# A change to a kernel

A Trainium2 kernel in raw Bass. Each change is traced through the code before it is run; then its result is given, and at the end why.

## The kernel

This version passes the check below. Parts that the changes do not touch are left out, as marked.

~~~python
from contextlib import ExitStack
import concourse.bass as bass
from concourse import mybir
P = 128
F32 = mybir.dt.float32
BF16 = mybir.dt.bfloat16
I32 = mybir.dt.int32
U32 = mybir.dt.uint32
U8 = mybir.dt.uint8
ALU = mybir.AluOpType
ACT = mybir.ActivationFunctionType
AX = mybir.AxisListType.X
EPS = 1e-5
# ... lines 14 to 20 stand in the diff
        sem = self.nc.alloc_semaphore(name=name)
        self.stage_sems.append(sem)
        return sem
# ... lines 24 to 28 left out
    def end_stage(self):
        clear(self, self.stage_sems + self.pool_dma_sems)
        for sem in self.stage_sems:
            self.nc.release_semaphore(sem)
        self.stage_sems = []
        self.pool_dma_used = 0
def rest(k, eng, sem, value):
    eng.wait_ge(sem, value)
def hold(k, eng, sem, value):
    eng.wait_ge(sem, value)
    eng.sem_inc(k.s_seen, 1)
def prime(k, eng, sems):
    for sem in sems:
        eng.dma_start(k.primed[k.n_primed:k.n_primed + 1], k.zero[0:1, 0:16]).then_inc(sem, 16)
        k.n_primed += 1
class Chain:
    def __init__(self, eng, sem, k=None, first=0, wait=rest):
        self.eng, self.sem, self.k, self.n, self.first, self.wait = eng, sem, k, 0, first, wait
    def __call__(self, ins):
        self.n += 1
        ins.then_inc(self.sem, 1)
        self.wait(self.k, self.eng, self.sem, self.first + self.n)
class LayerNorm:
    def __init__(self, k, sb):
        self.k = k
        self.s_step, self.s_var, self.s_std = (k.sem(n) for n in ("ln_step", "ln_var", "ln_std"))
        self.stats, self.mv, self.rstd = sb("ln_stats", [P, 6], F32), sb("ln_mv", [P, 2], F32), sb("ln_rstd", [P, 2], F32)
    def rows(self, v, t, x, out):
        k, rstd = self.k, self.rstd
        link = Chain(v, self.s_step, k, 3 * t, hold)
        link(v.bn_stats(self.stats[:], x))
        v.bn_aggr(self.mv[:], self.stats[:]).then_inc(self.s_var, 1)
        rest(k, v, self.s_std, t + 1)
        link(v.reciprocal(rstd[:, 1:2], rstd[:, 0:1]))
        link(v.tensor_scalar(out, x, self.mv[:, 0:1], rstd[:, 1:2], ALU.subtract, ALU.mult))
# ... lines 64 to 85 left out
def stage_edges(k, x, src, dst, etype):
    nc, NG = k.nc, k.NG
    H = NG // 2
# ... lines 89 to 91 left out
        k.sem(n) for n in ("e_fill", "e_ld", "e_cv", "e_tp", "e_ev", "e_dv", "e_pe", "e_pad"))
    with ExitStack() as st:
        sb = lambda n, s, d: st.enter_context(nc.sbuf_tensor(n, s, d))
# ... lines 95 to 100 left out
        t1 = sb("e_t1", [P, NG * PER], F32)
        t2 = sb("e_t2", [P, NG * PER], F32)
# ... lines 103 to 105 left out
        with nc.Block() as block:
            @block.gpsimd
            def _(pool):
                pool.memset(raw[:, 0], -1).then_inc(s_fill, 1)
                pool.memset(raw[:, 1:3], 0).then_inc(s_fill, 1)
                pool.memset(zpad[:], 0.0).then_inc(s_fill, 1)
            @block.sync
            def _(sp):
                sp.wait_ge(s_fill, 3)
                n = 0
                for a, v in enumerate((dst, src, etype)):
                    rows = v[0:full * EG].rearrange("(g e) -> g e", e=EG)
# ... lines 118 to 133 left out
                per = k.EX * k.CS * k.D // P // 8
                rows = k.buf[0:k.EX * k.CS].rearrange("(b p a) d -> b p (a d)", p=P, b=8)
# ... lines 136 to 200 left out
                def _(pool):
                    pool.iota(k.win_i[:], pattern=[[1, 1]], base=0, channel_multiplier=0).then_inc(k.s_win, 1)
                    pool.wait_ge(k.s_win, 1)
                @block.vector
                def _(v):
                    v.wait_ge(k.s_win, 1)
                    v.tensor_scalar(k.rel[:], k.dstf[:], k.win_f[:, 0:1], None, ALU.subtract).then_inc(k.s_win, 1)
                    v.wait_ge(k.s_win, 2)
                    v.tensor_scalar(k.win_f[:], k.win_f[:], float(WIN), None, ALU.add).then_inc(k.s_win, 1)
                    v.wait_ge(k.s_win, 3)
# ... lines 211 to 221 left out
def stage_degrees(k):
# ... lines 223 to 225 left out
    with ExitStack() as st:
        sb = lambda n, s, d: st.enter_context(nc.sbuf_tensor(n, s, d))
# ... lines 228 to 230 left out
        def run(fixed):
# ... lines 232 to 244 left out
                    def add(g, u):
                        at = (v.value_load(k.base[0:1, bass.ds(g, 1)], min_val=0, max_val=k.NP - WIN)
                              if fixed is None else fixed)
                        v.wait_ge(s_mm, g + 1)
                        v.wait_ge(s_add, g + 2)
                        v.tensor_tensor(k.degT[:, bass.ds(at, WIN)], k.degT[:, bass.ds(at, WIN)],
                                        ps[:, u, 0:WIN], ALU.add).then_inc(s_add, 1)
# ... lines 252 to 276 left out
            def _(v):
                link = Chain(v, k.sem("d_z"))
                link(v.memset(k.degT[:], 0.0))
                link(v.memset(k.win_f[:], 0.0))
# ... lines 281 to 285 left out
            def _(pe):
                for t in range(k.NT):
                    mm = pe.matmul(psr[:, t:t + 1], k.degT[:, t * P:(t + 1) * P], k.ones[0:k.R, 0:1],
                                   start=True, stop=True)
                mm.then_inc(s_row, 1)
            @block.scalar
            def _(act):
                act.wait_ge(s_c, 1)
                act.activation(k.dinv[:], k.dinv[:], ACT.Sqrt).then_inc(s_rt, 1)
            @block.vector
            def _(v):
                link = Chain(v, s_c)
                v.wait_ge(s_row, 1)
                link(v.tensor_scalar(k.dinv[:], psr[:, 0:k.NT], 1.0, None, ALU.add))
                v.wait_ge(s_rt, 1)
                link(v.reciprocal(k.dinv[:], k.dinv[:]))
                link(v.tensor_scalar(k.degT[:], k.degT[:], 1.0, None, ALU.max))
                link(v.reciprocal(k.degT[:], k.degT[:]))
def stage_relations(k, W_r, W0_w, W0_b):
    nc, D, R = k.nc, k.D, k.R
    NC = R * D // 512
    nm = ("r_w", "r_w0", "r_w0t", "r_w0c", "r_x0", "r_x1", "r_ln", "r_xn", "r_tp", "r_xt", "r_mm",
# ... lines 308 to 310 left out
    s_x, s_h, s_o = (s_x0, s_x1), (s_h0, s_h1), (s_o0, s_o1)
    with ExitStack() as st:
        sb = lambda n, s, d: st.enter_context(nc.sbuf_tensor(n, s, d))
        ps_ = lambda n, s: st.enter_context(nc.psum_tensor(n, s, F32))
# ... lines 315 to 328 left out
        with nc.Block() as block:
# ... lines 330 to 340 left out
            def _(v):
# ... lines 342 to 370 left out
                last = k.NT // 2 - 1
# ... lines 372 to 439 left out
    nc, D, NG = k.nc, k.D, k.NG
# ... lines 441 to 446 left out
        sb = lambda n, s, d: st.enter_context(nc.sbuf_tensor(name + n, s, d))
# ... lines 448 to 453 left out
        psw = st.enter_context(nc.psum_tensor(name + "psw", [P, 2, 512], F32))
# ... lines 455 to 509 left out
                    def add(g, u):
                        at = (v.value_load(k.base[0:1, bass.ds(g, 1)], min_val=0, max_val=k.NP - WIN)
                              if fixed is None else fixed)
                        v.wait_ge(s_mm, g + 3)
                        v.wait_ge(s_add, g + 2)
                        v.tensor_tensor(k.accT[:, :, bass.ds(at, WIN)], k.accT[:, :, bass.ds(at, WIN)],
                                        ps[:, u, :, 0:WIN], ALU.add).then_inc(s_add, 1)
# ... lines 517 to 572 left out
            def _(v):
                link = Chain(v, k.sem(name + "z"))
                link(v.memset(k.accT[:], 0.0))
                link(v.memset(k.win_f[:], 0.0))
        for_windows(k, name, run)
def stage_route(k, gate_w, gate_b):
    nc, D, NT, EX = k.nc, k.D, k.NT, k.EX
    (s_cs, s_cx, s_ld, s_x0, s_x1, s_tp, s_add, s_ln, s_xn, s_t2, s_xt, s_lg, s_lc, s_st, s_o0, s_o1, s_rt, s_ex, s_pe) = (
        (k.pool_dma_sem if n in ("o0", "o1") else k.sem)("g_" + n) for n in ("cs", "cx", "ld", "x0", "x1", "tp", "add", "ln", "xn", "t2", "xt", "lg", "lc", "st",
                                  "o0", "o1", "rt", "ex", "pe"))
    s_x, s_o = (s_x0, s_x1), (s_o0, s_o1)
    with ExitStack() as st:
        sb = lambda n, s, d=F32: st.enter_context(nc.sbuf_tensor("g_" + n, s, d))
        ps_ = lambda n, s: st.enter_context(nc.psum_tensor("g_" + n, s, F32))
# ... lines 587 to 591 left out
        xb = sb("xb", [P, 2, D])
# ... lines 593 to 595 left out
        lg = sb("lg", [P, NT, EX])
        psa = ps_("psa", [P, 2, 2, 256])
        pst = ps_("pst", [P, 2, 2, 256])
        psl = ps_("psl", [P, 2, 512])
        with nc.Block() as block:
            @block.sync
            def _(sp):
                sp.dma_start(gw[:], gate_w.rearrange("(k p) e -> p k e", p=P)).then_inc(s_ld, 16)
                sp.dma_start(gb[:], gate_b.partition_broadcast(P)).then_inc(s_ld, 16)
                with sp.Fori(0, NT // 2) as i:
                    for u in range(2):
                        rest(k, sp, s_add, 2 * i + u + 1)
                        sp.dma_start(xb[:, u], k.x1[bass.ds((2 * i + u) * P, P)]).then_inc(s_x[u], 16)
# ... lines 609 to 686 left out
        mx, me, se, pick, val = (sb(n, [P, NT]) for n in ("mx", "me", "se", "pick", "val"))
        e_, eq, oh, cum, tot = (sb(n, [P, NT, EX]) for n in ("e", "eq", "oh", "cum", "tot"))
# ... lines 689 to 695 left out
            def _(pool):
                pool.iota(tok_i[:], pattern=[[P, NT]], base=EX * k.CS, channel_multiplier=1).then_inc(s_st, 1)
                pool.wait_ge(s_st, 1)
                pool.tensor_copy(tok[:], tok_i[:]).then_inc(s_st, 1)
                pool.wait_ge(s_st, 2)
            @block.scalar
            def _(act):
                act.wait_ge(s_rt, 2)
                act.activation(e_[:], e_[:], ACT.Exp).then_inc(s_ex, 1)
            @block.tensor
            def _(pe):
                pe.wait_ge(s_rt, 9)
                pe.matmul(psl[:, 0, 0:N8], k.upper[:], oh[:].rearrange("p t e -> p (t e)"), start=True, stop=True)
                pe.matmul(psl[:, 1, 0:N8], k.ones[:], oh[:].rearrange("p t e -> p (t e)"),
                          start=True, stop=True).then_inc(s_pe, 1)
# ... lines 711 to 765 left out
def stage_experts(k, w1, b1, w2, b2):
    nc, D, EX, CS = k.nc, k.D, k.EX, k.CS
    F = w1.shape[2]
    FB, TB = F // P, CS // P
    nm = ("b", "bt", "bc", "w0", "w1", "v0", "v1", "x0", "x1", "c0", "c1", "tp", "tc", "h", "hc", "y", "yc", "sc")
    S = {n: (k.pool_dma_sem if n == "sc" else k.sem)("x_" + n) for n in nm}
    s_w, s_v, s_x, s_c = ((S[a + "0"], S[a + "1"]) for a in ("w", "v", "x", "c"))
    with ExitStack() as st:
        sb = lambda n, s, d=F32: st.enter_context(nc.sbuf_tensor("x_" + n, s, d))
        ps_ = lambda n, s: st.enter_context(nc.psum_tensor("x_" + n, s, F32))
# ... lines 776 to 779 left out
        xT = sb("xT", [P, 2, CS])
        hT = sb("hT", [P, FB, CS])
        ys = sb("ys", [P, TB, D])
        pst, psh, psy = ps_("pst", [P, 2, 512]), ps_("psh", [P, 4, 512]), ps_("psy", [P, 2, 512])
# ... lines 784 to 875 left out
def stage_combine(k, W):
    nc, D, NT = k.nc, k.D, k.NT
    nm = ("w", "x0", "x1", "i", "y0", "y1", "m", "g", "a", "ln", "xn", "tp", "xt", "mm", "ev", "o0", "o1", "q0", "q1")
    S = {n: (k.pool_dma_sem if n in ("y0", "y1", "o0", "o1", "q0", "q1") else k.sem)("c_" + n) for n in nm}
    s_x, s_y, s_o, s_q = ((S[a + "0"], S[a + "1"]) for a in ("x", "y", "o", "q"))
    with ExitStack() as st:
        sb = lambda n, s, d=F32: st.enter_context(nc.sbuf_tensor("c_" + n, s, d))
        ps_ = lambda n, s: st.enter_context(nc.psum_tensor("c_" + n, s, F32))
        w = sb("w", [P, 2, D])
        big, small, none = sb("big", [P, D]), sb("small", [P, D]), sb("none", [P, D])
        xb, yr, xo = sb("xb", [P, 2, D]), sb("yr", [P, 2, D]), sb("xo", [P, 2, D])
# ... lines 887 to 891 left out
        with nc.Block() as block:
            @block.sync
            def _(sp):
                sp.dma_start(w[:], W.rearrange("(k p) o -> p k o", p=P)).then_inc(S["w"], 16)
                with sp.Fori(0, NT // 2) as i:
                    for u in range(2):
                        t = 2 * i + u
                        rest(k, sp, S["a"], t + 1)
                        sp.dma_start(xb[:, u], k.x1[bass.ds(t * P, P)]).then_inc(s_x[u], 16)
            @block.gpsimd
            def _(pool):
# ... lines 903 to 927 left out
                last = NT // 2 - 1
# ... lines 929 to 973 left out
                pe.sem_inc(S["tp"], 2)
# ... lines 975 to 988 left out
def stage_x3(k, b):
    nc, D, NT = k.nc, k.D, k.NT
    nm = ("cs", "b", "x0", "x1", "z0", "z1", "tp", "a", "q", "ln", "xn", "t2", "xt", "o0", "o1")
    S = {n: (k.pool_dma_sem if n in ("o0", "o1") else k.sem)("n_" + n) for n in nm}
    s_x, s_z, s_o = ((S[a + "0"], S[a + "1"]) for a in ("x", "z", "o"))
    with ExitStack() as st:
        sb = lambda n, s, d=F32: st.enter_context(nc.sbuf_tensor("n_" + n, s, d))
        ps_ = lambda n, s: st.enter_context(nc.psum_tensor("n_" + n, s, F32))
        bs = sb("bs", [P, D])
        xb, gb, xo, xn = (sb(n, [P, 2, D]) for n in ("xb", "gb", "xo", "xn"))
# ... lines 999 to 1003 left out
        with nc.Block() as block:
# ... lines 1005 to 1024 left out
            def _(pe):
                pe.sem_inc(S["t2"], 2)
                def sums(i, u):
                    t = 2 * i + u
                    rest(k, pe, S["cs"], t + 1)
                    rest(k, pe, S["a"], t + 1)
                    for kk in range(2):
                        mm = pe.transpose(psa[:, u, kk * P:(kk + 1) * P], stg[:, u, kk], k.ident[:])
                    mm.then_inc(S["tp"], 1)
# ... lines 1034 to 1071 left out
            def _(v):
                v.sem_inc(S["a"], 2)
                v.wait_ge(S["b"], 16)
                with v.Fori(0, NT // 2) as i:
                    for u in range(2):
# ... lines 1077 to 1080 left out
                        link = Chain(v, S["q"], k, t * Q)
                        link(v.tensor_tensor(z[:], psa[:, u, 0:D], gb[:, u], ALU.add))
                        link(v.scalar_tensor_tensor(out=z[:], in0=z[:], scalar=k.dinv[:, bass.ds(t, 1)], in1=bs[:],
                                                    op0=ALU.mult, op1=ALU.add))
                        link(v.scalar_tensor_tensor(out=z2[:], in0=z[:], scalar=0.2, in1=z[:],
                                                    op0=ALU.mult, op1=ALU.max))
                        rest(k, v, s_o[u], 16 * (i + 1))
                        link(v.tensor_tensor(xo[:, u], xb[:, u], z2[:], ALU.add))
                        v.sem_inc(S["a"], 1)
# ... lines 1090 to 1096 stand in the diff
    S = {n: k.sem("i_" + n) for n in nm}
    s_o = (S["o0"], S["o1"])
    with ExitStack() as st:
        sb = lambda n, s, d=F32: st.enter_context(nc.sbuf_tensor("i_" + n, s, d))
        ps_ = lambda n, s: st.enter_context(nc.psum_tensor("i_" + n, s, F32))
        wr = sb("wr", [P, 8, 2 * P])
        wT = sb("wT", [P, 2, 8, P])
        br = sb("br", [16, P])
# ... lines 1105 to 1111 stand in the diff
                sp.dma_start(wr[:], W_ih.rearrange("(g p) d -> p g d", p=P)).then_inc(S["w"], 16)
                sp.dma_start(br[0:8], b_ih.rearrange("(g p) -> g p", p=P)).then_inc(S["w"], 16)
                sp.dma_start(br[8:16], b_hh.rearrange("(g p) -> g p", p=P)).then_inc(S["w"], 16)
                prime(k, sp, s_o)
                with sp.Fori(0, L // 2) as i:
                    for u in range(2):
                        s = 2 * i + u
                        rest(k, sp, S["ea"], 4 * s + 8)
                        rest(k, sp, S["ed"], 4 * s + 8)
                        sp.dma_start(k.xp[bass.ds(s, 1)].rearrange("o p g c -> p (o g) c"), xs[:, u]).then_inc(s_o[u], 16)
                for s in s_o:
                    sp.wait_ge(s, 16 * (L // 2 + 1))
            @block.tensor
            def _(pe):
                pe.wait_ge(S["w"], 48)
                for n in range(8):
                    if n >= 2:
                        pe.wait_ge(S["wc"], n - 1)
                    for kk in range(2):
                        mm = pe.transpose(psw[:, n % 2, kk * P:(kk + 1) * P], wr[:, GATES[n], kk * P:(kk + 1) * P], k.ident[:])
                    mm.then_inc(S["wt"], 1)
                pe.wait_ge(S["wc"], 8)
                pe.transpose(psw[:, 0, 0:16], br[:], k.ident[0:16, 0:16]).then_inc(S["wt"], 1)
# ... lines 1135 to 1146 left out
            def _(act):
                act.wait_ge(S["bs"], 8)
                act.sem_inc(S["ea"], 4)
                with act.Fori(0, L // 2) as i:
                    for u in range(2):
                        s = 2 * i + u
                        rest(k, act, s_o[u], 16 * (i + 1))
                        for n in range(0, 8, 2):
                            rest(k, act, S["mm"], 8 * s + n + 1)
                            act.activation(xs[:, u, n], psm[:, n % 4, 0:C], ACT.Identity, bias=bsum[:, n:n + 1]
                                           ).then_inc(S["ea"], 1)
            @block.vector
            def _(v):
                for n in range(8):
                    v.wait_ge(S["wt"], n + 1)
                    v.tensor_copy(wT[:, :, n], psw[:, n % 2, 0:2 * P].rearrange("p (k t) -> p k t", k=2)).then_inc(S["wc"], 1)
                v.wait_ge(S["wt"], 9)
                v.tensor_copy(wr[:, 0, 0:8], psw[:, 0, 0:8]).then_inc(S["b"], 1)
                v.wait_ge(S["b"], 1)
                for n in range(8):
                    g = GATES[n]
                    v.tensor_tensor(bsum[:, n:n + 1], psw[:, 0, 8 + g:9 + g], wr[:, 0, g:g + 1], ALU.add).then_inc(S["bs"], 1)
                v.wait_ge(S["bs"], 8)
                v.sem_inc(S["ed"], 4)
                with v.Fori(0, L // 2) as i:
                    for u in range(2):
                        s = 2 * i + u
                        rest(k, v, s_o[u], 16 * (i + 1))
                        for n in range(1, 8, 2):
                            rest(k, v, S["mm"], 8 * s + n + 1)
                            v.tensor_scalar(xs[:, u, n], psm[:, n % 4, 0:C], bsum[:, n:n + 1], None, ALU.add
# ... lines 1178 to 1184 stand in the diff
    s_x = (S["x0"], S["x1"])
    sb = lambda n, s, d=F32: st.enter_context(nc.sbuf_tensor("l_" + n, s, d))
    ps_ = lambda n, s: st.enter_context(nc.psum_tensor("l_" + n, s, F32))
    k.hall = sb("hall", [P, L + 1, 2, C])
    with ExitStack() as st:
        wr = sb("wr", [P, 8, 2 * P])
        wT = sb("wT", [P, 2, 8, P])
# ... lines 1192 to 1209 stand in the diff
                sp.dma_start(wr[:], W_hh.rearrange("(g p) d -> p g d", p=P)).then_inc(S["w"], 16)
            @block.tensor
            def _(pe):
                pe.wait_ge(S["w"], 16)
                for n in range(8):
                    if n >= 2:
                        pe.wait_ge(S["wc"], n - 1)
                    for kk in range(2):
                        mm = pe.transpose(psw[:, n % 2, kk * P:(kk + 1) * P], wr[:, GATES[n], kk * P:(kk + 1) * P], k.ident[:])
                    mm.then_inc(S["wt"], 1)
            @block.vector
            def _(v):
                link = Chain(v, S["z"])
                for n in range(8):
                    v.wait_ge(S["wt"], n + 1)
                    v.tensor_copy(wT[:, :, n], psw[:, n % 2, 0:2 * P].rearrange("p (k t) -> p k t", k=2)).then_inc(S["wc"], 1)
                link(v.memset(k.hall[:, 0], 0.0))
                link(v.memset(cell[:], 0.0))
                link(v.memset(cell0[:], 0.0))
        sems = [S[n] for n in nm[3:] if n != "z"]
        def sweep():
            with nc.Block() as block:
                @block.sync
                def _(sp):
# ... lines 1234 to 1318 stand in the diff
                    v.wait_ge(S["pe"], 1)
                    link(v.tensor_scalar(okf[:], psk[0:1, 0:1], TOTAL - 0.5, None, ALU.is_lt))
                    link(v.tensor_copy(flag[:], okf[:]))
                    link(v.tensor_copy(cell0[:, :, 1:C], cell[:, :, 0:C - 1]))
                    link(v.tensor_copy(k.hnext[:], k.hall[:, L, :, 0:C - 1]))
                @block.tensor
                def _(pe):
                    pe.wait_ge(S["q"], 5)
                    pe.matmul(psk[0:1, 0:1], oks[:, 0:1], k.ones[:, 0:1], start=True, stop=True).then_inc(S["pe"], 1)
            clear(k, sems)
        def next_pass():
            with nc.Block() as block:
                @block.vector
                def _(v):
                    link = Chain(v, S["q"])
                    link(v.tensor_copy(k.hall[:, 0, :, 1:C], k.hnext[:]))
                    link(v.tensor_copy(cell[:], cell0[:]))
            clear(k, (S["q"],))
            sweep()
# ... lines 1338 to 1355 stand in the diff
        sb = lambda n, s, d=F32: st.enter_context(nc.sbuf_tensor("o_" + n, s, d))
# ... lines 1357 to 1384 stand in the diff
                sp.dma_start(wl[:], W_lin).then_inc(S["ld"], 16)
                sp.dma_start(bl[:], b_lin.partition_broadcast(P)).then_inc(S["ld"], 16)
                sp.dma_start(fwb[:], fw.rearrange("a d -> (a d)").partition_broadcast(P)).then_inc(S["ld"], 16)
                sp.dma_start(bwb[:], bw.rearrange("a d -> (a d)").partition_broadcast(P)).then_inc(S["ld"], 16)
            @block.tensor
# ... lines 1390 to 1506 stand in the diff
                     L1_ffn_bw_att, out):
    k = K()
    k.nc = nc
    k.N, k.D = x.shape
    k.E = src.shape[0]
    k.R = L0_gnn_W_r.shape[0]
    k.EX = L0_ffn_gate_w.shape[1]
    k.NT = -(-k.N // P)
    k.NT += k.NT % 2
    k.NP = k.NT * P
    k.NG = -(-k.E // EG)
# ... lines 1518 to 1525 stand in the diff
        dram = lambda n, s, d=F32: nc.dram_tensor("scratch_" + n, s, d, **k_kinds.get(n, {})).ap()
        k.s_seen, k.s_win = (ctx.enter_context(nc.semaphore(n)) for n in ("seen", "win"))
        k.xpad, k.x1, k.x2, k.x3, k.gtab = (dram(n, (k.NP, k.D)) for n in ("xpad", "x1", "x2", "x3", "gtab"))
        k.primed, k.n_primed = dram("primed", (64, 16)), 0
        k.typ = dram("typ", (k.NG * EG,), I32)
        k.hrel = dram("hrel", (k.NP, k.R * k.D))
        k.buf = dram("buf", (k.EX * k.CS + k.NP, k.D))
# ... lines 1533 to 1535 left out
        k.iota, k.part = sb("iota", [P, P]), sb("part", [P, 1])
        k.ones, k.zero, k.ident, k.upper, k.strict = (sb(n, [P, P]) for n in ("ones", "zero", "ident", "upper", "strict"))
        k.dinv, k.gate = sb("dinv", [P, k.NT]), sb("gate", [P, k.NT])
# ... lines 1539 to 1605 left out
~~~

## The check

Each version is built for the chip and then run in the instruction-level simulator with its race detector on. The run must end, and the outputs must be finite and agree with the reference within bounds. A version can fail by a data race, a semaphore race, a deadlock, NaN or inf, wrong values, a read of memory that it has not written, or a refusal by the build. The simulator fills memory that was never written with NaN and refuses most reads of bytes that still belong to an earlier tile. The race detector takes semaphore waits and drains, with what follows from them, as order. Queue order serves between TensorE's matmuls and transposes, except in the row-tile case below; on another engine it does not order a compute instruction's write after an earlier compute instruction's read, whatever the distance. It also counts as data races, when nothing orders them, two engines on one PSUM bank and 32-partition quadrant, reads included; two matmuls from different row tiles of one tiling mode into one bank and quadrant; and two Pool instructions in which different Q7 cores both read or both write the same 16 partitions, the cores being counted from each operand's start partition. A wait on an engine's compute instruction covers its earlier compute instructions. Most reads of SBUF or PSUM bytes last written under another tensor's name are refused, padding included.

## Change 1, to the kernel above

~~~diff
--- before.py
+++ after.py
@@ -14,7 +14,7 @@
 WIN = 128
 PER = 4
 EG = PER * P
-FAST_PASSES = 3
+FAST_PASSES = 4
 TOL = 2.0 ** -20
 class K:
     def sem(self, name):
@@ -1090,7 +1090,7 @@
                         rest(k, v, S["t2"], t + 1)
                         ln.rows(v, t, xo[:, u], xn[:, u])
                         v.sem_inc(S["xn"], 1)
-GATES = (0, 1, 2, 3, 6, 7, 4, 5)
+GATES = (0, 1, 2, 3, 4, 5, 6, 7)
 def stage_inputs(k, W_ih, b_ih, b_hh):
     nc, C, L = k.nc, k.C, k.L
     nm = ("w", "b", "wt", "wc", "mm", "ea", "ed", "o0", "o1", "bs")
@@ -1105,7 +1105,7 @@
         bsum = sb("bsum", [P, 8])
         xs = sb("xs", [P, 2, 8, C])
         psw, psm = ps_("psw", [P, 2, 512]), ps_("psm", [P, 4, 512])
-        xT = k.accT[:, :, 0:k.N].rearrange("p k (c s) -> p k s c", s=L)
+        xT = k.accT[:].rearrange("p k (c s) -> p k s c", s=L)
         with nc.Block() as block:
             @block.sync
             def _(sp):
@@ -1178,7 +1178,7 @@
                                             ).then_inc(S["ed"], 1)
 def stage_lstm(k, st, W_hh):
     nc, C, L = k.nc, k.C, k.L
-    halves = ((0, (C + 1) // 2), ((C + 1) // 2, C))
+    halves = ((0, C // 2), (C // 2, C))
     nm = ("w", "wt", "wc", "x0", "x1", "z", "mm0", "mm1", "ga0", "ga1", "sg0", "sg1", "cc0", "cc1", "tc0", "tc1",
           "h0", "h1", "d0", "d1", "e", "q", "pe")
     S = {n: k.sem("l_" + n) for n in nm}
@@ -1192,18 +1192,19 @@
         cell = sb("cell", [P, 2, C])
         cell0 = sb("cell0", [P, 2, C])
         xq = sb("xq", [P, 2, 8, C])
-        H = halves[0][1]
+        H = C // 2
         gate = [sb(f"gate{x}", [P, 8, H]) for x in range(2)]
         tig = [sb(f"tig{x}", [P, 2, H]) for x in range(2)]
         tfc = [sb(f"tfc{x}", [P, 2, H]) for x in range(2)]
         tc = [sb(f"tc{x}", [P, 2, H]) for x in range(2)]
-        moved = sb("moved", [P, 2, 2, C - 1])
+        moved = sb("moved", [P, 2, 2, -(-k.N // L) - 1])
         oks = sb("oks", [P, 2])
         okf = sb("okf", [1, 1])
         flag = sb("flag", [1, 1], I32)
         psw = ps_("psw", [P, 2, 512])
-        psg = [ps_(f"psg{x}", [P, 8, 64]) for x in range(2)]
-        psk = ps_("psk", [P, 512])
+        psg = [ps_(f"psg{x}", [P, 12, P]) for x in range(2)]
+        bank = lambda n: n if n < 6 else n + 2
+        psk = psw[:, 0]
         with nc.Block() as block:
             @block.sync
             def _(sp):
@@ -1234,85 +1235,80 @@
                     with sp.Fori(0, L // 2) as i:
                         for u in range(2):
                             s = 2 * i + u
-                            rest(k, sp, S["ga0"], s + 1)
-                            rest(k, sp, S["ga1"], s + 1)
+                            rest(k, sp, S["h0"], s + 1)
+                            rest(k, sp, S["h1"], s + 1)
                             sp.dma_start(xq[:, u], k.xp[bass.ds(s, 1)].rearrange("o p g c -> p (o g) c")
                                          ).then_inc(s_x[u], 16)
                 @block.tensor
                 def _(pe):
                     with pe.Fori(0, L) as s:
                         for x, (a, b) in enumerate(halves):
-                            rest(k, pe, S[f"h{x}"], s + 1)
-                            rest(k, pe, S[f"ga{x}"], s + 2)
+                            rest(k, pe, S[f"ga{x}"], 2 * s + 2)
+                            rest(k, pe, S[f"h{x}"], s + 2)
                             for n in range(8):
                                 for kk in range(2):
-                                    mm = pe.matmul(psg[x][:, n, 0:b - a], wT[:, kk, n],
+                                    mm = pe.matmul(psg[x][:, bank(n), 0:b - a], wT[:, kk, n],
                                                    k.hall[:, bass.ds(s, 1), kk, a:b].rearrange("p o c -> p (o c)"),
                                                    start=(kk == 0), stop=(kk == 1))
-                            mm.then_inc(S[f"mm{x}"], 1)
+                                if n in (5, 7):
+                                    mm.then_inc(S[f"mm{x}"], 1)
                 @block.vector
                 def _(v):
                     v.sem_inc(S["ga0"], 2)
                     v.sem_inc(S["ga1"], 2)
-                    v.sem_inc(S["h0"], 1)
-                    v.sem_inc(S["h1"], 1)
+                    v.sem_inc(S["h0"], 2)
+                    v.sem_inc(S["h1"], 2)
                     def add(i, u, x):
                         s, (a, b) = 2 * i + u, halves[x]
                         rest(k, v, s_x[u], 16 * (i + 1))
-                        rest(k, v, S[f"h{x}"], s + 1)
-                        rest(k, v, S[f"mm{x}"], s + 1)
-                        v.tensor_tensor(gate[x][:, :, 0:b - a], psg[x][:, :, 0:b - a], xq[:, u, :, a:b], ALU.add
-                                        ).then_inc(S[f"ga{x}"], 1)
+                        rest(k, v, S[f"h{x}"], s + 2)
+                        for n, (c, d) in enumerate(((0, 6), (6, 8))):
+                            rest(k, v, S[f"mm{x}"], 2 * s + n + 1)
+                            v.tensor_tensor(gate[x][:, c:d], psg[x][:, bank(c):bank(c) + d - c, 0:b - a], xq[:, u, c:d, a:b], ALU.add
+                                            ).then_inc(S[f"ga{x}"], 1)
                     def cells(i, u, x):
                         s, (a, b) = 2 * i + u, halves[x]
-                        n = b - a
-                        rest(k, v, S[f"sg{x}"], 2 * s + 2)
-                        v.tensor_tensor(tfc[x][:, :, 0:n], gate[x][:, 2:4, 0:n], cell[:, :, a:b], ALU.mult)
-                        v.tensor_tensor(tig[x][:, :, 0:n], gate[x][:, 0:2, 0:n], gate[x][:, 6:8, 0:n], ALU.mult
+                        rest(k, v, S[f"sg{x}"], 3 * s + 1)
+                        v.tensor_tensor(tfc[x][:], gate[x][:, 2:4], cell[:, :, a:b], ALU.mult)
+                        rest(k, v, S[f"sg{x}"], 3 * s + 2)
+                        v.tensor_tensor(tig[x][:], gate[x][:, 0:2], gate[x][:, 4:6], ALU.mult
                                         ).then_inc(S[f"d{x}"], 1)
                         rest(k, v, S[f"d{x}"], s + 1)
-                        v.tensor_tensor(cell[:, :, a:b], tfc[x][:, :, 0:n], tig[x][:, :, 0:n], ALU.add
-                                        ).then_inc(S[f"cc{x}"], 1)
+                        v.tensor_tensor(cell[:, :, a:b], tfc[x][:], tig[x][:], ALU.add).then_inc(S[f"cc{x}"], 1)
                     def state(i, u, x):
                         s, (a, b) = 2 * i + u, halves[x]
+                        rest(k, v, S[f"sg{x}"], 3 * s + 3)
                         rest(k, v, S[f"tc{x}"], s + 1)
                         v.tensor_tensor(k.hall[:, bass.ds(s + 1, 1), :, a:b].rearrange("p o k c -> p (o k) c"),
-                                        gate[x][:, 4:6, 0:b - a], tc[x][:, :, 0:b - a], ALU.mult
-                                        ).then_inc(S[f"h{x}"], 1)
+                                        gate[x][:, 6:8], tc[x][:], ALU.mult).then_inc(S[f"h{x}"], 1)
                     with v.Fori(0, L // 2) as i:
                         for u in range(2):
-                            add(i, u, 0)
-                            cells(i, u, 0)
-                            add(i, u, 1)
-                            state(i, u, 0)
-                            cells(i, u, 1)
-                            state(i, u, 1)
+                            for x in range(2):
+                                add(i, u, x)
+                                cells(i, u, x)
+                                state(i, u, x)
                 @block.scalar
                 def _(act):
                     act.activation(tc[0][:, 0, 0:1], k.zero[:, 0:1], ACT.Sigmoid)
                     act.activation(tc[0][:, 0, 1:2], k.zero[:, 0:1], ACT.Tanh).then_inc(S["e"], 1)
                     act.wait_ge(S["e"], 1)
-                    def gates(s, x):
-                        n = halves[x][1] - halves[x][0]
-                        rest(k, act, S[f"ga{x}"], s + 3)
-                        act.activation(gate[x][:, 0:6, 0:n], gate[x][:, 0:6, 0:n], ACT.Sigmoid).then_inc(S[f"sg{x}"], 1)
-                        act.activation(gate[x][:, 6:8, 0:n], gate[x][:, 6:8, 0:n], ACT.Tanh).then_inc(S[f"sg{x}"], 1)
-                    def cells(s, x):
-                        a, b = halves[x]
-                        rest(k, act, S[f"cc{x}"], s + 1)
-                        act.activation(tc[x][:, :, 0:b - a], cell[:, :, a:b], ACT.Tanh).then_inc(S[f"tc{x}"], 1)
                     with act.Fori(0, L) as s:
-                        gates(s, 0)
-                        cells(s, 0)
-                        gates(s, 1)
-                        cells(s, 1)
-            TOTAL = float(2 * 2 * (C - 1) * P)
+                        for x, (a, b) in enumerate(halves):
+                            rest(k, act, S[f"ga{x}"], 2 * s + 3)
+                            act.activation(gate[x][:, 0:4], gate[x][:, 0:4], ACT.Sigmoid).then_inc(S[f"sg{x}"], 1)
+                            act.activation(gate[x][:, 4:6], gate[x][:, 4:6], ACT.Tanh).then_inc(S[f"sg{x}"], 1)
+                            rest(k, act, S[f"ga{x}"], 2 * s + 4)
+                            act.activation(gate[x][:, 6:8], gate[x][:, 6:8], ACT.Sigmoid).then_inc(S[f"sg{x}"], 1)
+                            rest(k, act, S[f"cc{x}"], s + 1)
+                            act.activation(tc[x][:], cell[:, :, a:b], ACT.Tanh).then_inc(S[f"tc{x}"], 1)
+            CU = -(-k.N // L)
+            TOTAL = float(2 * 2 * (CU - 1) * P)
             with nc.Block() as block:
                 @block.vector
                 def _(v):
                     link = Chain(v, S["q"])
-                    link(v.tensor_tensor(moved[:, 0], k.hall[:, L, :, 0:C - 1], k.hall[:, 0, :, 1:C], ALU.subtract))
-                    link(v.tensor_tensor(moved[:, 1], cell[:, :, 0:C - 1], cell0[:, :, 1:C], ALU.subtract))
+                    link(v.tensor_tensor(moved[:, 0], k.hall[:, L, :, 0:CU - 1], k.hall[:, 0, :, 1:CU], ALU.subtract))
+                    link(v.tensor_tensor(moved[:, 1], cell[:, :, 0:CU - 1], cell0[:, :, 1:CU], ALU.subtract))
                     link(v.tensor_tensor(moved[:], moved[:], moved[:], ALU.mult))
                     link(v.tensor_scalar(moved[:], moved[:], TOL * TOL, None, ALU.is_le))
                     link(v.tensor_reduce(oks[:, 0:1], moved[:].rearrange("p a k c -> p (a k c)"), AX, ALU.add))
@@ -1338,18 +1334,19 @@
         sweep()
         with nc.Fori(0, FAST_PASSES - 1):
             next_pass()
-        moving = lambda: nc.values_load(flag[0:1, 0:1], min_val=0, max_val=1) > 0
-        with nc.If(moving()):
+        with nc.If(nc.values_load(flag[0:1, 0:1], min_val=0, max_val=1) > 0):
             with nc.Fori(0, C - FAST_PASSES):
-                with nc.If(moving()):
-                    next_pass()
-                nc.all_engine_barrier()
+                next_pass()
         nc.all_engine_barrier()
 def stage_output(k, W_lin, b_lin, fw, bw, out):
-    nc, D, C, L = k.nc, k.D, k.C, k.L
-    T = 2 * L
-    NO = (C + 1) // 2
-    nm = ("ha", "hb", "ld", "wt", "wc", "tp", "lg", "a", "s", "tot", "totc", "x0", "x1", "t2", "w", "pf", "q", "o0", "o1", "sm")
+    nc, D, C, L, NT = k.nc, k.D, k.C, k.L, k.NT
+    CT = P // L
+    NO = -(-k.N // P)
+    last = k.N - (NO - 1) * P
+    assert NO % 2 == 1 and NO >= NT - 1
+    n_pick = 5 + (NO < NT)
+    nm = ("ld", "wt", "wc", "hs", "tp", "ea", "ed", "g", "w", "run", "tot", "tc", "x0", "x1", "a", "pf", "q", "f",
+          "o0", "o1")
     S = {n: (k.pool_dma_sem if n in ("o0", "o1") else k.sem)("o_" + n) for n in nm}
     s_x, s_o = (S["x0"], S["x1"]), (S["o0"], S["o1"])
     with ExitStack() as st:
@@ -1357,28 +1354,15 @@
         ps_ = lambda n, s: st.enter_context(nc.psum_tensor("o_" + n, s, F32))
         wl, wlT = sb("wl", [2, D]), sb("wlT", [P, 2, 2])
         bl, fwb, bwb = sb("bl", [P, 2]), sb("fwb", [P, D]), sb("bwb", [P, D])
-        lt = sb("lt", [P, 2])
-        pickg = sb("pickg", [P, NO])
-        run = sb("run", [P, D])
-        totb = sb("totb", [P, D])
-        w = sb("w_", [P, 2, D])
-        xb, ob = sb("xb", [P, 2, D]), sb("ob", [P, 2, D])
-        t1, t2 = sb("t1", [P, D]), sb("t2_", [P, D])
-        hs = sb("hs", [P, 2, 2, T])
-        psh, psl, psp, pss = ps_("psh", [P, 2, 512]), ps_("psl", [P, 2, 512]), ps_("psp", [P, 2, 512]), ps_("pss", [P, 512])
-        A, B = 4, 8
-        def copies(act, sem, used, per):
-            def tile(m, n, u):
-                hold(k, act, used, per * (m + 1))
-                for kk in range(2):
-                    ins = act.copy(hs[:, u, kk, 0:n * L].rearrange("p (c s) -> p c s", s=L),
-                                   k.hall[:, 1:L + 1, kk, :].rearrange("p s c -> p c s")[:, bass.ds(2 * m, n), :])
-                ins.then_inc(sem, 1)
-            act.sem_inc(used, 2 * per)
-            with act.Fori(0, NO // 2) as i:
-                for u in range(2):
-                    tile(2 * i + u, 2, u)
-            tile(NO - 1, 1, 0)
+        lt, pick = sb("lt", [P, NT, 2]), sb("pick", [P, NT])
+        hs = sb("hs", [P, 2, 2, P])
+        hrow, w = sb("hrow", [P, NT, D]), sb("w_", [P, NT, D])
+        run, totb = sb("run", [P, 2, D]), sb("totb", [P, D])
+        xb, ob, a1 = sb("xb", [P, 2, D]), sb("ob", [P, 2, D]), sb("a1", [P, D])
+        t1, t2 = sb("t1", [P, 2, D]), sb("t2_", [P, 2, D])
+        psh, psl, psp, pss = ps_("psh", [P, 2, 512]), ps_("psl", [P, NT, 2]), ps_("psp", [P, 2, 512]), ps_("pss", [P, 512])
+        psw = ps_("psw", [P, 512])
+        row = lambda a, t: a[:, bass.ds(t, 1), :].rearrange("p o d -> p (o d)")
         with nc.Block() as block:
             @block.sync
             def _(sp):
@@ -1390,117 +1374,151 @@
             def _(pe):
                 pe.wait_ge(S["ld"], 64)
                 for kk in range(2):
-                    mm = pe.transpose(psl[:, 0, kk * 2:kk * 2 + 2], wl[:, kk * P:(kk + 1) * P], k.ident[0:2, 0:2])
+                    mm = pe.transpose(psw[:, kk * 2:kk * 2 + 2], wl[:, kk * P:(kk + 1) * P], k.ident[0:2, 0:2])
                 mm.then_inc(S["wt"], 1)
                 pe.wait_ge(S["wc"], 1)
-                def tile(m, n, u):
-                    rest(k, pe, S["ha"], m + 1)
-                    rest(k, pe, S["s"], m + 1)
-                    for kk in range(2):
-                        mm = pe.transpose(psh[0:n * L, u, kk * P:(kk + 1) * P], hs[:, u, kk, 0:n * L], k.ident[:])
-                    for kk in range(2):
-                        mm = pe.matmul(psl[0:n * L, u, 0:2], hs[:, u, kk, 0:n * L], wlT[:, kk], start=(kk == 0), stop=(kk == 1))
-                    mm.then_inc(S["lg"], 1)
-                with pe.Fori(0, NO // 2) as i:
-                    for u in range(2):
-                        tile(2 * i + u, 2, u)
-                tile(NO - 1, 1, 0)
-                pe.wait_ge(S["s"], NO + 2)
-                pe.matmul(pss[:, 0:D], k.ones[:], run[:], start=True, stop=True).then_inc(S["tot"], 1)
+                pe.sem_inc(S["tp"], 2)
+                with pe.Fori(0, NT // 2) as i:
+                    for u in range(2):
+                        t = 2 * i + u
+                        rest(k, pe, S["hs"], t + 1)
+                        rest(k, pe, S["ea"], t + 1)
+                        for kk in range(2):
+                            pe.transpose(psh[:, u, kk * P:(kk + 1) * P], hs[:, u, kk], k.ident[:])
+                        for kk in range(2):
+                            mm = pe.matmul(psl[:, bass.ds(t, 1), :].rearrange("p o l -> p (o l)"), hs[:, u, kk],
+                                           wlT[:, kk], start=(kk == 0), stop=(kk == 1))
+                        mm.then_inc(S["tp"], 1)
             @block.scalar
             def _(act):
-                copies(act, S["ha"], S["lg"], 1)
+                with act.Fori(0, NT // 2) as i:
+                    for u in range(2):
+                        t = 2 * i + u
+                        hold(k, act, S["tp"], t + 1)
+                        act.copy(hs[:, u].rearrange("p k (c s) -> p k c s", s=L),
+                                 k.hall[:, 1:L + 1].rearrange("p s k c -> p k c s")[:, :, bass.ds(t * CT, CT), :]
+                                 ).then_inc(S["hs"], 1)
             @block.vector
             def _(v):
                 v.wait_ge(S["wt"], 1)
-                v.tensor_copy(wlT[:].rearrange("p k l -> p (k l)"), psl[:, 0, 0:4]).then_inc(S["wc"], 1)
-                link = Chain(v, S["sm"])
+                v.tensor_copy(wlT[:].rearrange("p k l -> p (k l)"), psw[:, 0:4]).then_inc(S["wc"], 1)
+                v.sem_inc(S["ea"], 2)
+                with v.Fori(0, NT // 2) as i:
+                    for u in range(2):
+                        t = 2 * i + u
+                        hold(k, v, S["tp"], t + 3)
+                        v.tensor_copy(row(hrow, t), psh[:, u, 0:D]).then_inc(S["ea"], 1)
+                link = Chain(v, S["g"])
+                link(v.tensor_tensor(lt[:], psl[:], bl[:].rearrange("p (o l) -> p o l", o=1)
+                                     .broadcast_to([P, NT, 2]), ALU.add))
+                link(v.tensor_tensor(pick[:].rearrange("p (t o) -> p t o", o=1), lt[:, :, 1:2], lt[:, :, 0:1],
+                                     ALU.is_gt))
+                link(v.tensor_copy(a1[:, 0:1], k.part[:, 0:1]))
+                link(v.tensor_scalar(a1[:, 0:1], a1[:, 0:1], float(last), None, ALU.is_lt))
+                link(v.tensor_tensor(pick[:, NO - 1:NO], pick[:, NO - 1:NO], a1[:, 0:1], ALU.mult))
+                if NO < NT:
+                    link(v.memset(pick[:, NO:NT], 0.0))
+        over = lambda a, n, m: a[:, n:m].rearrange("p (t o) -> p t o", o=1).broadcast_to([P, m - n, D])
+        cut = NT * 2 // 3
+        with nc.Block() as block:
+            @block.vector
+            def _(v):
+                link = Chain(v, S["w"])
+                link(v.tensor_tensor(w[:, 0:cut], hrow[:, 0:cut], over(pick, 0, cut), ALU.mult))
+                link(v.tensor_tensor(fwb[:], fwb[:], bwb[:], ALU.subtract))
                 link(v.memset(run[:], 0.0))
-                v.sem_inc(S["s"], 2)
-                def tile(m, n, u):
-                    r = n * L
-                    rest(k, v, S["lg"], m + 3)
-                    link = Chain(v, S["a"], k, m * A)
-                    link(v.tensor_tensor(lt[0:r], psl[0:r, u, 0:2], bl[0:r], ALU.add))
-                    g = pickg[0:r, bass.ds(m, 1)]
-                    link(v.tensor_tensor(g, lt[0:r, 1:2], lt[0:r, 0:1], ALU.is_gt))
-                    link(v.tensor_scalar(t1[0:r], psh[0:r, u, 0:D], g, None, ALU.mult))
-                    link(v.tensor_tensor(run[0:r], run[0:r], t1[0:r], ALU.add))
-                    v.sem_inc(S["s"], 1)
-                with v.Fori(0, NO // 2) as i:
-                    for u in range(2):
-                        tile(2 * i + u, 2, u)
-                tile(NO - 1, 1, 0)
-                v.wait_ge(S["tot"], 1)
-                v.tensor_tensor(totb[:], pss[:, 0:D], bwb[:], ALU.mult).then_inc(S["totc"], 1)
-                v.tensor_tensor(fwb[:], fwb[:], bwb[:], ALU.subtract).then_inc(S["totc"], 1)
-                v.memset(run[:], 0.0).then_inc(S["totc"], 1)
-                v.wait_ge(S["totc"], 3)
+                v.wait_ge(S["q"], 1)
+                link(v.tensor_tensor(totb[:], pss[:, 0:D], t1[:, 0], ALU.add))
+                link(v.tensor_tensor(totb[:], totb[:], bwb[:], ALU.mult))
+            @block.gpsimd
+            def _(pool):
+                pool.tensor_tensor(w[:, cut:NT], hrow[:, cut:NT], over(pick, cut, NT), ALU.mult).then_inc(S["a"], 1)
+            @block.tensor
+            def _(pe):
+                pe.wait_ge(S["w"], 1)
+                pe.wait_ge(S["a"], 1)
+                for t in range(0, NT, 2):
+                    mm = pe.matmul(pss[:, 0:2 * D], k.ones[:], w[:, t:t + 2].rearrange("p t d -> p (t d)"),
+                                   start=(t == 0), stop=(t == NT - 2))
+                mm.then_inc(S["f"], 1)
+            @block.scalar
+            def _(act):
+                act.wait_ge(S["f"], 1)
+                act.copy(t1[:, 0], pss[:, D:2 * D]).then_inc(S["q"], 1)
+        nc.gpsimd.sem_clear(S["a"])
+        nc.all_engine_barrier()
+        E_ = 3
         with nc.Block() as block:
             @block.sync
             def _(sp):
-                def tile(m, n, u, j):
-                    rest(k, sp, S["q"], B * m + 1)
-                    sp.dma_start(xb[0:n * L, u], k.x3[bass.ds(m * T, n * L)]).then_inc(s_x[u], 16)
+                def load(t, u, r):
+                    rest(k, sp, S["ed"], t + 1)
+                    sp.dma_start(xb[0:r, u], k.x3[bass.ds(t * P, r)]).then_inc(s_x[u], 16)
                 with sp.Fori(0, NO // 2) as i:
                     for u in range(2):
-                        tile(2 * i + u, 2, u, i)
-                tile(NO - 1, 1, 0, NO // 2)
+                        load(2 * i + u, u, P)
+                load(NO - 1, 0, last)
             @block.gpsimd
             def _(pool):
                 prime(k, pool, s_o)
-                def tile(m, n, u):
-                    hold(k, pool, S["q"], B * (m + 1) + 1)
-                    pool.dma_start(out[bass.ds(m * T, n * L)], ob[0:n * L, u]).then_inc(s_o[u], 16)
-                with pool.Fori(0, NO // 2) as i:
-                    for u in range(2):
-                        tile(2 * i + u, 2, u)
-                tile(NO - 1, 1, 0)
+                def part(i, t, u, r):
+                    hold(k, pool, s_x[u], 16 * (i + 1))
+                    hold(k, pool, S["ed"], t + 1)
+                    link = Chain(pool, S["a"], k, E_ * t, hold)
+                    link(pool.tensor_tensor(a1[0:r], row(w, t)[0:r], bwb[0:r], ALU.mult))
+                    link(pool.tensor_tensor(t1[0:r, u], xb[0:r, u], totb[0:r], ALU.add))
+                    link(pool.tensor_tensor(t1[0:r, u], t1[0:r, u], a1[0:r], ALU.subtract))
+                def store(t, u, r):
+                    hold(k, pool, S["ed"], t + 3)
+                    pool.dma_start(out[bass.ds(t * P, r)], ob[0:r, u]).then_inc(s_o[u], 16)
+                part(0, 0, 0, P)
+                with pool.Fori(0, NO // 2 - 1) as i:
+                    part(i, 2 * i + 1, 1, P)
+                    store(2 * i, 0, P)
+                    part(i + 1, 2 * i + 2, 0, P)
+                    store(2 * i + 1, 1, P)
+                part(NO // 2 - 1, NO - 2, 1, P)
+                store(NO - 3, 0, P)
+                part(NO // 2, NO - 1, 0, last)
+                store(NO - 2, 1, P)
+                store(NO - 1, 0, last)
                 pool.wait_ge(s_o[0], 16 * (NO // 2 + 2))
                 pool.wait_ge(s_o[1], 16 * (NO // 2 + 1))
             @block.tensor
             def _(pe):
-                def tile(m, n, u):
-                    r = n * L
-                    rest(k, pe, S["hb"], m + 1)
-                    rest(k, pe, S["q"], B * m + 1)
-                    for kk in range(2):
-                        mm = pe.transpose(psh[0:r, u, kk * P:(kk + 1) * P], hs[:, u, kk, 0:r], k.ident[:])
-                    mm.then_inc(S["t2"], 1)
-                    rest(k, pe, S["w"], m + 1)
-                    pe.matmul(psp[0:r, u, 0:D], k.ones[:, 0:r], run[:], start=True, stop=False)
-                    pe.matmul(psp[0:r, u, 0:D], k.strict[0:r, 0:r], w[0:r, u], start=False, stop=True).then_inc(S["pf"], 1)
+                def before(t, u, r):
+                    rest(k, pe, S["run"], t + 1)
+                    rest(k, pe, S["ed"], t + 1)
+                    pe.matmul(psp[0:r, u, 0:D], k.ones[:, 0:r], run[:, u], start=True, stop=False)
+                    pe.matmul(psp[0:r, u, 0:D], k.strict[:, 0:r], row(w, t), start=False, stop=True).then_inc(S["pf"], 1)
                 with pe.Fori(0, NO // 2) as i:
                     for u in range(2):
-                        tile(2 * i + u, 2, u)
-                tile(NO - 1, 1, 0)
-            @block.scalar
-            def _(act):
-                copies(act, S["hb"], S["t2"], 1)
+                        before(2 * i + u, u, P)
+                before(NO - 1, 0, last)
             @block.vector
             def _(v):
-                v.sem_inc(S["q"], 1)
-                def tile(m, n, u, i):
-                    r = n * L
-                    link = Chain(v, S["q"], k, m * B + 1)
-                    rest(k, v, S["t2"], m + 3)
-                    link(v.tensor_scalar(w[0:r, u], psh[0:r, u, 0:D], pickg[0:r, bass.ds(m, 1)], None, ALU.mult))
-                    v.sem_inc(S["w"], 1)
-                    rest(k, v, s_x[u], 16 * (i + 1))
+                v.sem_inc(S["ed"], 2)
+                v.sem_inc(S["pf"], 1)
+                v.sem_inc(S["run"], 1)
+                def sums(t, u):
+                    rest(k, v, S["pf"], t + 1)
+                    rest(k, v, S["run"], t + 1)
+                    v.tensor_tensor(run[:, 1 - u], run[:, u], row(w, t), ALU.add).then_inc(S["run"], 1)
+                def rows(i, t, u, r):
                     rest(k, v, s_o[u], 16 * (i + 1))
-                    link(v.scalar_tensor_tensor(out=t1[0:r], in0=psh[0:r, u, 0:D], scalar=2.0, in1=xb[0:r, u],
-                                                op0=ALU.mult, op1=ALU.add))
-                    link(v.tensor_tensor(t2[0:r], w[0:r, u], bwb[0:r], ALU.mult))
-                    link(v.tensor_tensor(t1[0:r], t1[0:r], t2[0:r], ALU.subtract))
-                    link(v.tensor_tensor(t1[0:r], t1[0:r], totb[0:r], ALU.add))
-                    rest(k, v, S["pf"], m + 1)
-                    link(v.tensor_tensor(t2[0:r], psp[0:r, u, 0:D], fwb[0:r], ALU.mult))
-                    link(v.tensor_tensor(run[0:r], run[0:r], w[0:r, u], ALU.add))
-                    link(v.tensor_tensor(ob[0:r, u], t1[0:r], t2[0:r], ALU.add))
+                    rest(k, v, S["a"], E_ * (t + 1))
+                    v.scalar_tensor_tensor(out=t2[0:r, u], in0=row(hrow, t)[0:r], scalar=2.0, in1=t1[0:r, u],
+                                           op0=ALU.mult, op1=ALU.add).then_inc(S["g"], 1)
+                    rest(k, v, S["pf"], t + 2)
+                    v.tensor_tensor(ob[0:r, u], psp[0:r, u, 0:D], fwb[0:r], ALU.mult).then_inc(S["g"], 1)
+                    rest(k, v, S["g"], n_pick + 2 * (t + 1))
+                    v.tensor_tensor(ob[0:r, u], ob[0:r, u], t2[0:r, u], ALU.add).then_inc(S["ed"], 1)
+                v.wait_ge(S["g"], n_pick)
                 with v.Fori(0, NO // 2) as i:
                     for u in range(2):
-                        tile(2 * i + u, 2, u, i)
-                tile(NO - 1, 1, 0, NO // 2)
+                        sums(2 * i + u, u)
+                        rows(i, 2 * i + u, u, P)
+                rows(NO // 2, NO - 1, 0, last)
 def gnn_moe_gcn_lstm(nc, x, src, dst, edge_type_16, L0_gnn_W_r, L0_gnn_W0_w, L0_gnn_W0_b, L0_ffn_gate_w,
                      L0_ffn_gate_b, L0_ffn_w1, L0_ffn_b1, L0_ffn_w2, L0_ffn_b2, L1_gnn_W, L1_gnn_b, L1_ffn_W_ih,
                      L1_ffn_W_hh, L1_ffn_b_ih, L1_ffn_b_hh, L1_ffn_W_lin, L1_ffn_b_lin, L1_ffn_fw_att,
@@ -1518,8 +1536,9 @@
     assert k.NG % 2 == 0 and k.D == 2 * P
     k.CAP = -(-5 * k.N // (4 * k.EX))
     k.CS = -(-k.CAP // 512) * 512
-    k.C, k.L = 125, k.N // 125
-    assert k.C * k.L == k.N and k.L % 2 == 0
+    k.L = 32
+    k.C = k.NP // k.L
+    assert k.C % 2 == 0 and k.C // 2 <= P and P % k.L == 0
     with ExitStack() as ctx:
         k.stage_sems, k.pool_dma_sems, k.pool_dma_used = [], [], 0
         sb = lambda n, s, d=F32: ctx.enter_context(nc.sbuf_tensor("k_" + n, s, d))
~~~

### Trace

1. Hunks in order.
- `FAST_PASSES` 3 to 4. `GATES` becomes the identity.
- `xT` in the inputs stage takes all of `accT` instead of `0:k.N`.
- LSTM: `halves` equal, `H = C // 2`, full-width tiles, `moved` of `-(-k.N // L) - 1` columns, `psg` of 12 slots of 128, `psk = psw[:, 0]`.
- Sweep: new counts on `ga`, `h`, `mm`, `sg`, and a new order on Vector, Scalar, PE and sync.
- Tail: CU chunks compared, one `If`, no inner `If` or barrier.
- Output stage rewritten: `hrow` and `w` whole in SBUF, Pool takes part, and `S["a"]` is cleared midway.
- `k.L = 32`, `k.C = k.NP // k.L`.

2. Which N survives the asserts? N is not printed. The passing code asserts `k.C * k.L == k.N` with L even, and `psh` with 2L rows on partitions needs 2L <= 128, so N is a multiple of 250 up to 8000. `NO % 2 == 1 and NO >= NT - 1` then leaves, for example, 5500, 6000, 7000 or 8000. N = 4000 gives NO = 32 and would stop the build. The numbers below use 6000: NT 48, NP 6144, C 192, H 96, NO 47, last 112, CU 188.

3. Space. At 6000, `hall` is 33·2·192·4 = 50688 bytes, `hrow` and `w` are 49152 each, and the other output tiles are about 18 KB: about 167 KB. At 8000 the same sum is 67584 + 131072 + about 18200 = 216856, above about 208 KiB. What else is live stands partly in lines left out, so the total cannot be formed. This stays a real risk.

4. Gate order. Slots are now i 0:2, f 2:4, g 4:6, o 6:8. Scalar does Sigmoid on 0:4, Tanh on 4:6, Sigmoid on 6:8; `tig` uses 0:2 and 4:6, `tfc` uses 2:4, `state` uses 6:8. The mapping is consistent.

5. PSUM banks in the sweep. One `psg` is 12·512 = 6144 bytes, three banks. `bank` puts gates 0-3 in the first, 4-5 in the second, 6-7 (slots 8, 9) in the third. `psw` 2 + 3 + 3 = 8 banks. Can Vector read a bank that PE is writing? `mm` rises after n = 5 and n = 7. Vector reads `0:6` after `2 * s + 1` while PE writes only slots 8 and 9, and reads `8:10` after `2 * s + 2`. PE re-enters after `ga >= 2 * s + 2`: initial 2 plus two per step, so both adds of s - 1 are done. Different banks throughout.

6. Counts. `h` starts at 2. At s = 0, PE needs ga 2 and h 2, present. At s = 16 it needs ga 34 and h 18, which are 2 + 32 and 2 + 16. At s = 31 it needs 64 and 33. Scalar waits `2 * s + 3` and `2 * s + 4`, the first and second add. `sg` rises three times: 3s+1, 3s+2, 3s+3, matching the waits in `cells` and `state`. No wait precedes its own source.

7. Reuse of `xq`. Sync at s = 2 waits h0 >= 3 and h1 >= 3. h1 reaches 3 with `state(0, x=1)`, issued after both halves' adds, and a wait on it covers the earlier instructions. `gate[x]` is rewritten after `h{x} >= s + 2`, which also covers the reads of `tfc`, `tig` and the write of `cell`. `tc` is rewritten by Scalar after `cc >= s + 1`, which follows `state(s-1)`. Scalar's reads of `cell` are covered by the `tc` wait in `state`.

8. Convergence tail. `psk[0:1, 0:1]` writes `psw` bank 0, whose readers finished in an earlier block, and Vector reads it after `S["pe"]`. `moved` has 187 columns; TOTAL = 2·2·187·128 = 95744, exact in fp32. Does dropping the inner `If` harm anything? Extra passes recompute a fixed point; C - 4 passes plus the four reach C. Values hold, only time can grow. Four passes compare states three chunks (96 steps) deep.

9. Padding columns of `accT`. Columns N to NP are now read. `x3` loops over all NT tiles, and `accT` is cleared at the start of aggregation; the lines filling it here are left out. The pad chunks come last, so they reach no earlier chunk.

10. Output block one. `tp` starts at 2; Scalar waits t + 1, so `hs[u]` at t = 2 needs PE's t = 0. PE waits `ea >= t + 1`, Vector's copy of t - 2. Vector waits t + 3. `psh[u]` alternates banks. `psl` columns keep earlier data because, as the Trainium skill's PSUM page says, `first_mm` clears bits and not data, and each pair's group closes before the next opens. `psl` is `[P, NT, 2]`, 384 bytes: whether later tensors start on a bank is the builder's matter and not printed; if unpadded, `pss` would straddle banks. `n_pick` = 6 matches five links plus the memset.

11. Block two. Vector writes `w[:, 0:32]`, Pool `w[:, 32:48]`; both operands are SBUF, legal for Pool. PE waits `w >= 1` and `a >= 1`, and 24 matmuls of 512 columns accumulate in the `pss` bank. Scalar copies the upper half after `f`; Vector reads `pss` after `q`. Is `sem_clear(S["a"])` ordered with PE's wait? It stands after the block's end. The passing `copies` also rewrites `hs` across a block end with no other wait against PE's last reads, which shows the end joins engines; the barrier after it precedes the new increments.

12. Block three. Pool `part(t)` waits x, then `ed >= t + 1`, giving `rows(t-2)`; its three links reach 3(t+1), which `rows` awaits. Loop i = 0..21 does parts 1..44 and stores 0..43; the tail does part 45, store 44, part 46, stores 45, 46. `rows(46)` waits s_o[0] >= 16·24: prime plus 23 stores. The final waits 16·25 and 16·24 match.

13. Prefix. `run` starts at 1; `before(t)` needs t + 1, from `sums(t-1)` writing `run[:, u]`. `sums(t)` overwrites the half that `before(t-1)` read, after `pf >= t + 1`, where 1 + t counts it done. `rows` reads `psp[u]` after `pf >= t + 2`; PE refills it after `ed >= t + 1`. `before(46)` needs run 47 = 1 + 46. `g` reaches 6 + 2(t+1) before the in-place add. A cycle between store and rows? `rows(t)` needs store t - 2, issued after part t - 1, which needs only `rows(t-3)`. No cycle.

14. Values. x3 + total·bw - w·bw + 2h + prefix·(fw - bw) equals the old sum, and last-tile `pick` is masked at 112 rows.

15. Weighing. No ordering or value fault is established. Riskiest new access: the split `psg` read beside PE's writes, closed by `if n in (5, 7)` with the third bank apart. What remains open is space, with N and other tiles unseen, and placement of the short `psl`. The forecast is a pass, with a build refusal as the main alternative.

Verdict before the run: it passes the check (chance of passing: 64 in 100).

### Result

The version passed the check.

## Why change 1 passed

A near version failed with a data race:

~~~text
PsumBankConflict: PSUM bank conflict (core 0): DVE READ(l_psg0) and the earlier PE WRITE(l_psg0) both use PSUM bank 3, partitions 0-31, and nothing orders them: the earlier instruction is PE instruction #7944 and engine DVE is only synchronized with PE instructions through #7940.
Prior Instruction I-6012 :  PE Matmult out=[dt.float32@l_psg0_set+896:[[1024, 128], [1, 100]]] in=[dt.float32@l_hall_set:R[PE_tmp_5996][[13200, 128], [1, 100]], dt.float32@l_wT_set+1920:[[2048, 128], [1, 128]]] start_tensor_calc=False stop_tensor_calc=True tile_size=(128, 128) tile_position=(0, 0)  update:S[l_mm0]++1
[cut]
~~~

From that version to this one (the hunks that bear on the fault; 5 others are left out):

~~~diff
--- before.py
+++ after.py
@@ -1198,11 +1198,12 @@
         tfc = [sb(f"tfc{x}", [P, 2, H]) for x in range(2)]
         tc = [sb(f"tc{x}", [P, 2, H]) for x in range(2)]
-        moved = sb("moved", [P, 2, 2, C - 1])
+        moved = sb("moved", [P, 2, 2, -(-k.N // L) - 1])
         oks = sb("oks", [P, 2])
         okf = sb("okf", [1, 1])
         flag = sb("flag", [1, 1], I32)
         psw = ps_("psw", [P, 2, 512])
-        psg = [ps_(f"psg{x}", [P, 8, P]) for x in range(2)]
-        psk = ps_("psk", [P, 512])
+        psg = [ps_(f"psg{x}", [P, 12, P]) for x in range(2)]
+        bank = lambda n: n if n < 6 else n + 2
+        psk = psw[:, 0]
         with nc.Block() as block:
             @block.sync
@@ -1247,5 +1248,5 @@
                             for n in range(8):
                                 for kk in range(2):
-                                    mm = pe.matmul(psg[x][:, n, 0:b - a], wT[:, kk, n],
+                                    mm = pe.matmul(psg[x][:, bank(n), 0:b - a], wT[:, kk, n],
                                                    k.hall[:, bass.ds(s, 1), kk, a:b].rearrange("p o c -> p (o c)"),
                                                    start=(kk == 0), stop=(kk == 1))
@@ -1264,5 +1265,5 @@
                         for n, (c, d) in enumerate(((0, 6), (6, 8))):
                             rest(k, v, S[f"mm{x}"], 2 * s + n + 1)
-                            v.tensor_tensor(gate[x][:, c:d], psg[x][:, c:d, 0:b - a], xq[:, u, c:d, a:b], ALU.add
+                            v.tensor_tensor(gate[x][:, c:d], psg[x][:, bank(c):bank(c) + d - c, 0:b - a], xq[:, u, c:d, a:b], ALU.add
                                             ).then_inc(S[f"ga{x}"], 1)
                     def cells(i, u, x):
~~~

The easiest place to break is the sweep, where Vector reads six gates of `psg[x]` while PE is still writing the last two. The deciding rule is in the check and on the Trainium skill's PSUM page: two engines on one bank and quadrant at once collide, even at different columns.

The near version held `psg` as `[P, 8, P]`. Gates 0-3 filled one bank and 4-7 the next, so a read of `c:d` = 0:6 touched the bank where PE was writing gates 6 and 7. The message matches this. Offset 896 is slot 7 (7·128), and the write at #7944 is four matmuls past #7940, that is, two for each of gates 6 and 7. With `psw` in banks 0-1, `l_psg0` covers 2-3, and bank 3 is the shared one.

This version has `psg` as `[P, 12, P]` and `bank = lambda n: n if n < 6 else n + 2`. Gates 6 and 7 sit at slots 8 and 9, in a third bank of their own. PE writes `bank(n)` and Vector reads `bank(c):bank(c) + d - c`. The next step's writes wait for `ga` of `2 * s + 2`, both earlier adds. `psk = psw[:, 0]` keeps the total at 2 + 3 + 3 = 8 banks.

On a chip. No chip run of this version is shown, and a pass in the simulator leaves that open.

The trace in hindsight. The forecast was right. Step 5 decided it: it placed gates 4-5 and 6-7 in separate banks and matched the two `mm` increments to the two reads. 

Its worked size of 6000 was a guess. The printed width 100 gives H 100, C 200 and NP 6400, and under step 2's own constraints N is 6250. Its formulas hold there too.

Steps 3 and 9 rested on left-out lines, and step 10 left the placement of `psl` to the builder. The pass settles that space sufficed, that the build accepted `psl`, and that the padding did no visible damage in the simulator. Step 11 closes the order at the block end by analogy with the passing `copies`; the race detector raised nothing there.

To carry over. When one engine starts reading part of a PSUM tile before PE has written the rest, work out the bank of every slot in bytes: the read part and the part still being written must share no 2 KiB bank in the same quadrant.
